# A change to a kernel

A Trainium2 kernel in raw Bass for eight cores. Each change is traced through the code before it is run; then its result is given, and at the end why.

## The inputs

From the reference program:

~~~python
kernel_name = 'mk_seq_postln_d1_jaxref_1024_1cb6d5'
def setup_inputs(seed: int = 0):
    np.random.seed(seed)
    _w = jnp.asarray
    def _L0_attn_setup():
        import jax, jax.numpy as jnp
        import numpy as np
        NUM_HEADS = 16
        key = jax.random.key(seed)
        kx, kq, kk, kv = jax.random.split(key, 4)
        N, S, D = (2, 4096, 1024)
        scale = 1.0 / np.sqrt(D)
        x = jax.random.normal(kx, (N, S, D), dtype=jnp.float32)
        Wq = jax.random.normal(kq, (D, D), dtype=jnp.float32) * scale
        Wk = jax.random.normal(kk, (D, D), dtype=jnp.float32) * scale
        Wv = jax.random.normal(kv, (D, D), dtype=jnp.float32) * scale
        return {'x': x, 'Wq': Wq, 'Wk': Wk, 'Wv': Wv}
    _L0_attn_in = _L0_attn_setup()
    def _L0_ffn_setup():
        import jax, jax.numpy as jnp
        import numpy as np
        HIDDEN = 1024
        NUM_EXPERTS = 16
        TOP_K = 6
        EPS = 1e-10
        key = jax.random.key(seed)
        k1, k2, k3, k4 = jax.random.split(key, 4)
        tokens = jax.random.normal(k1, (4, 2048, HIDDEN), dtype=jnp.float32)
        bound = 1.0 / np.sqrt(HIDDEN)
        router_w = jax.random.uniform(k2, (NUM_EXPERTS, HIDDEN), jnp.float32, -bound, bound)
        router_b = jax.random.uniform(k3, (NUM_EXPERTS,), jnp.float32, -bound, bound)
        expert_w = jax.random.normal(k4, (NUM_EXPERTS, HIDDEN, HIDDEN), dtype=jnp.float32) / np.sqrt(HIDDEN)
        return {'tokens': tokens, 'router_w': router_w, 'router_b': router_b, 'expert_w': expert_w}
    _L0_ffn_in = _L0_ffn_setup()
    _d = {
        "L0_attn_x": _L0_attn_in["x"],
        "L0_attn_Wq": _L0_attn_in["Wq"],
        "L0_attn_Wk": _L0_attn_in["Wk"],
        "L0_attn_Wv": _L0_attn_in["Wv"],
        "L0_ffn_router_w": _L0_ffn_in["router_w"],
        "L0_ffn_router_b": _L0_ffn_in["router_b"],
        "L0_ffn_expert_w": _L0_ffn_in["expert_w"],
    }
    _x0 = _d["L0_attn_x"]
    _d["L0_attn_x"] = jax.random.normal(jax.random.fold_in(jax.random.key(seed), 1), (4, 4096, 1024), dtype=_x0.dtype)
    del _x0
    return _d
~~~

## The kernel

This version passes the check below.

~~~python
import numpy as np
import ml_dtypes
import concourse.bass as bass
import concourse.mybir as mybir
from concourse.bass_utils import run_bass_kernel_spmd
dt = mybir.dt
AF = mybir.ActivationFunctionType
ALU = mybir.AluOpType
AX = mybir.AxisListType
BF16 = ml_dtypes.bfloat16
D = 1024
SQ = 4096
TOK = 2048
NE = 16
CH = 8
NPAIR = 8
NSEC = SQ // 512
NKC = SQ // 128
NQB = TOK // 256
NT = TOK // 128
WPB = NKC // 2
NWIN = NPAIR * NQB * WPB
EPS_LN = 1e-5
EPS_MOE = 1e-10
VW = 66
RING = 6
MM512 = 216.0
class Line:
    def __init__(self, sem):
        self.sem = sem
        self.n = 0
        self.fns = []
        self.passed = {}
    def do(self, fn):
        self.fns.append(fn)
    def tick(self, fn):
        self.n += 1
        self.fns.append(lambda e: fn(e).then_inc(self.sem, 1))
        return (self.sem, self.n)
    def wait(self, token):
        if token is None:
            return
        sem, v = token
        if self.passed.get(id(sem), 0) >= v:
            return
        self.passed[id(sem)] = v
        self.fns.append(lambda e: e.wait_ge(sem, v))
def build():
    nc = bass.Bass("TRN2", target_bir_lowering=False)
    d_xs = nc.dram_tensor("xs", [NSEC, 128, 4096], dt.float32, kind="ExternalInput").ap()
    d_xtm = nc.dram_tensor("xtm", [TOK, D], dt.float32, kind="ExternalInput").ap()
    d_wp = nc.dram_tensor("wp", [NPAIR, 128, 3072], dt.float32, kind="ExternalInput").ap()
    d_rw = nc.dram_tensor("rw", [128, CH * NE], dt.float32, kind="ExternalInput").ap()
    d_rb = nc.dram_tensor("rb", [128, 2 * NE], dt.float32, kind="ExternalInput").ap()
    d_ew = nc.dram_tensor("ew", [NE, 128, CH * D], dt.float32, kind="ExternalInput").ap()
    d_idb = nc.dram_tensor("idb", [128, 128], dt.bfloat16, kind="ExternalInput").ap()
    d_y = nc.dram_tensor("y", [TOK, D], dt.float32, kind="ExternalOutput").ap()
    cms = []
    def alloc(name, shape, dtype, psum=False):
        cm = nc.psum_tensor(name, shape, dtype) if psum else nc.sbuf_tensor(name, shape, dtype)
        cms.append(cm)
        return cm.__enter__()
    def mksem(name):
        cm = nc.semaphore(name)
        cms.append(cm)
        return cm.__enter__()
    idb = alloc("s_idb", [128, 128], dt.bfloat16)
    rwb = alloc("s_rwb", [128, CH * NE], dt.bfloat16)
    rb2 = alloc("s_rb2", [128, 2 * NE], dt.float32)
    XT = alloc("s_XT", [128, NSEC * 4096], dt.bfloat16)
    ACC = alloc("s_ACC", [128, NT * D], dt.float32)
    KV = alloc("s_KV", [128, 2 * (SQ + NKC * 2 * VW + TOK)], dt.bfloat16)
    WP = alloc("s_WP", [128, 2 * 3072], dt.bfloat16)
    PR = alloc("s_PR", [128, RING * 1024], dt.bfloat16)
    X1B = alloc("s_X1B", [128, 2 * D], dt.bfloat16)
    OB = alloc("s_OB", [128, 2 * 264], dt.float32)
    TMP = alloc("s_TMP", [128, 256], dt.float32)
    RZ = alloc("s_RZ", [128, 4], dt.float32)
    GT = alloc("s_GT", [128, NT * NE], dt.float32)
    EP2 = alloc("s_EP2", [128, NT], dt.float32)
    ST = alloc("s_ST", [128, 12], dt.float32)
    MV = alloc("s_MV", [128, NT * 2], dt.float32)
    LV = alloc("s_LV", [128, NT], dt.float32)
    RS = alloc("s_RS", [128, NT], dt.float32)
    LG = alloc("s_LG", [128, 32], dt.float32)
    EX = alloc("s_EX", [128, 32], dt.float32)
    SL = alloc("s_SL", [128, 32], dt.float32)
    M8 = alloc("s_M8", [128, 16], dt.float32)
    SM = alloc("s_SM", [128, 20], dt.float32)
    PS = alloc("s_PS", [128, 4096], dt.float32, psum=True)
    def bank(i, w=512):
        return PS[:, i * 512: i * 512 + w]
    def kt_buf(c):
        return KV[:, (c % 2) * SQ: (c % 2 + 1) * SQ]
    VOFF = 2 * SQ
    VSZ = NKC * 2 * VW
    def v_buf(c):
        return KV[:, VOFF + (c % 2) * VSZ: VOFF + (c % 2 + 1) * VSZ]
    QOFF = VOFF + 2 * VSZ
    def q_buf(c):
        return KV[:, QOFF + (c % 2) * TOK: QOFF + (c % 2 + 1) * TOK]
    def w_buf(c, m):
        o = (c % 2) * 3072 + m * 1024
        return WP[:, o: o + 1024]
    def xsec(s):
        return XT[:, s * 4096: (s + 1) * 4096]
    def acc(t, lo=0, hi=D):
        return ACC[:, t * D + lo: t * D + hi]
    X1T = XT[:, 0:NT * D]
    EWB = [XT[:, 16384:24576], XT[:, 24576:32768], KV[:, 0:8192], KV[:, 8192:16384]]
    gC = mksem("gC")
    gX = [mksem(f"gX{s}") for s in range(NSEC)]
    gW = [mksem("gW0"), mksem("gW1")]
    gE = [mksem(f"gE{i}") for i in range(4)]
    yA = [mksem(f"yA{i}") for i in range(NQB)]
    yO = mksem("yO")
    T = Line(mksem("tS"))
    V = Line(mksem("vS"))
    S = Line(mksem("sS"))
    G = Line(mksem("pS"))
    Y = Line(mksem("yS"))
    def load(line, dst, src, sem):
        line.do(lambda e: e.dma_start(out=dst, in_=src).then_inc(sem, 16))
    def vdrain():
        V.do(lambda v: v.drain())
    w_tok = {}
    x_tok = {}
    def load_w(c, gate=None):
        G.wait(gate)
        load(G, WP[:, (c % 2) * 3072: (c % 2 + 1) * 3072], d_wp[c], gW[c % 2])
        w_tok[c] = (gW[c % 2], 16 * (c // 2 + 1))
    load_w(0)
    for s in range(NSEC):
        load(G, xsec(s), d_xs[s], gX[s])
        x_tok[s] = (gX[s], 16)
    load_w(1)
    load(G, rwb[:, :], d_rw, gC)
    load(G, idb[:, :], d_idb, gC)
    load(G, rb2[:, :], d_rb, gC)
    const_tok = (gC, 48)
    x0_tok = {}
    Y.wait(x_tok[NSEC - 2])
    for t in range(NT):
        load(Y, acc(t), d_xtm[t * 128:(t + 1) * 128, :], yA[t // 2])
        x0_tok[t // 2] = (yA[t // 2], 32)
    V.do(lambda v: v.memset(KV[:, VOFF:VOFF + 2 * VSZ], 1.0))
    vdrain()
    free = {b: [] for b in range(8)}
    fill_banks = [[4, 5, 7]]
    fu = [0]
    k_tok, q_tok, v_tok = {}, {}, {}
    unfinished = [False]
    def claim(b):
        for tok in free[b]:
            T.wait(tok)
    def fill_bank():
        b = fill_banks[0][fu[0] % len(fill_banks[0])]
        fu[0] += 1
        claim(b)
        return b
    def unit_kq(c, s, m):
        b = fill_bank()
        T.wait(w_tok[c])
        T.wait(x_tok[s])
        for dc in range(CH):
            def mm(t, dc=dc):
                return t.matmul(bank(b), w_buf(c, m)[:, dc * 128:(dc + 1) * 128],
                                xsec(s)[:, dc * 512:(dc + 1) * 512],
                                start=(dc == 0), stop=(dc == CH - 1))
            unfinished[0] = dc < CH - 1
            if dc < CH - 1:
                T.do(mm)
            else:
                done = T.tick(mm)
            if dc < CH - 1:
                yield MM512
        V.wait(done)
        dst = (kt_buf(c) if m == 0 else q_buf(c))[:, s * 512:(s + 1) * 512]
        tok = V.tick(lambda v: v.tensor_copy(dst, bank(b)))
        free[b] = [tok]
        (k_tok if m == 0 else q_tok)[(c, s)] = tok
        yield MM512
    def unit_v(c, s):
        b = fill_bank()
        T.wait(w_tok[c])
        T.wait(x_tok[s])
        for tt in range(4):
            for dc in range(CH):
                def mm(t, dc=dc, tt=tt):
                    return t.matmul(
                        PS[:, b * 512 + tt * 128: b * 512 + (tt + 1) * 128],
                        xsec(s)[:, dc * 512 + tt * 128: dc * 512 + (tt + 1) * 128],
                        w_buf(c, 2)[:, dc * 128:(dc + 1) * 128],
                        start=(dc == 0), stop=(dc == CH - 1))
                if (tt, dc) != (3, CH - 1):
                    T.do(mm)
                else:
                    done = T.tick(mm)
                unfinished[0] = (tt, dc) != (3, CH - 1)
                if dc % 4 == 3 and unfinished[0]:
                    yield MM512
        V.wait(done)
        dst = v_buf(c).rearrange("p (k h w) -> p k h w", h=2, w=VW)[:, s * 4:(s + 1) * 4, :, 0:64]
        src = bank(b).rearrange("p (k h w) -> p k h w", h=2, w=64)
        tok = V.tick(lambda v: v.tensor_copy(dst, src))
        free[b] = [tok]
        v_tok[(c, s)] = tok
        yield MM512
    def run(unit):
        for _ in unit:
            pass
    act = {}
    pending = []
    credit = [0.0]
    def fill(ns):
        credit[0] = min(credit[0] + ns, 5 * MM512)
        while pending and credit[0] >= MM512 / 2:
            cost = next(pending[0], None)
            if cost is None:
                pending.pop(0)
                continue
            credit[0] -= cost
            if not unfinished[0]:
                break
    def settle():
        while unfinished[0]:
            next(pending[0])
    def need(table, key):
        while key not in table:
            if next(pending[0], None) is None:
                pending.pop(0)
        return table[key]
    def split(n):
        c, r = divmod(n, NQB * WPB)
        qb, w = divmod(r, WPB)
        return c, qb, 2 * w
    def slot_of(n):
        return n % 2 if n < WPB else n % 3
    def scores(n):
        c, qb, kc = split(n)
        i = slot_of(n)
        claim(2 * i)
        claim(2 * i + 1)
        T.wait(need(k_tok, (c, kc // 4)))
        T.wait(need(q_tok, (c, qb // 2)))
        for k in range(2):
            for h in range(2):
                def mm(t, h=h, k=k):
                    rows = slice(h * 64, (h + 1) * 64)
                    o = (2 * i + h) * 512 + k * 256
                    return t.matmul(PS[:, o:o + 256],
                                    kt_buf(c)[rows, (kc + k) * 128:(kc + k + 1) * 128],
                                    q_buf(c)[rows, qb * 256:(qb + 1) * 256],
                                    start=True, stop=True, tile_position=(h * 64, 0))
                if (k, h) == (1, 1):
                    done = T.tick(mm)
                else:
                    T.do(mm)
        S.wait(done)
        act[n] = S.tick(lambda s: s.activation(
            PR[:, (n % RING) * 1024:(n % RING + 1) * 1024],
            PS[:, i * 1024:(i + 1) * 1024], AF.Exp, bias=-3.0, scale=0.125))
        free[2 * i] = free[2 * i + 1] = [act[n]]
    def values(n):
        c, qb, kc = split(n)
        T.wait(act[n])
        T.wait(need(v_tok, (c, kc // 4)))
        if kc == 0:
            claim(6)
        for k in range(2):
            for h in range(2):
                for q in range(2):
                    def mm(t, h=h, q=q, k=k):
                        o = 6 * 512 + (h * 2 + q) * VW
                        p = (n % RING) * 1024 + h * 512 + k * 256 + q * 128
                        v0 = ((kc + k) * 2 + h) * VW
                        return t.matmul(PS[:, o:o + 65], PR[:, p:p + 128],
                                        v_buf(c)[:, v0:v0 + 65],
                                        start=(kc + k == 0 and h == 0 and q == 0),
                                        stop=(kc + k == NKC - 1), skip_group_check=True)
                    if kc + k == NKC - 1 and h == 1 and q == 1:
                        epilogue(c, qb, T.tick(mm))
                    else:
                        T.do(mm)
    epi_tok = {}
    def epilogue(c, qb, done):
        ob = OB[:, (qb % 2) * 264:(qb % 2 + 1) * 264]
        V.wait(done)
        tok = V.tick(lambda v: v.tensor_copy(
            ob.rearrange("p (g w) -> p g w", w=VW)[:, :, 0:65],
            bank(6, 264).rearrange("p (g w) -> p g w", w=VW)[:, :, 0:65]))
        free[6] = [tok]
        epi_tok[(c, qb)] = tok
        V.wait(x0_tok[qb])
        o = ob.rearrange("p (h q w) -> p h q w", h=2, w=VW)
        rz = RZ[:, :].rearrange("p (h q) -> p h q", h=2)
        tmp = TMP[:, :].rearrange("p (h q w) -> p h q w", h=2, w=64)
        a = ACC[:, qb * 2 * D:(qb + 1) * 2 * D].rearrange("p (q w) -> p q w", q=2)
        vdrain()
        V.do(lambda v: v.reciprocal(rz, o[:, :, :, 64]))
        vdrain()
        for h in range(2):
            V.do(lambda v, h=h: v.tensor_tensor(
                tmp[:, h], o[:, h, :, 0:64],
                rz[:, h].unsqueeze(2).to_broadcast([128, 2, 64]), ALU.mult))
        vdrain()
        for h in range(2):
            lo = (2 * c + h) * 64
            V.do(lambda v, h=h, lo=lo: v.tensor_tensor(
                a[:, :, lo:lo + 64], tmp[:, h], a[:, :, lo:lo + 64], ALU.add))
    x1_tok, x1t_tok, gate_tok, mv_tok, rs_tok = {}, {}, {}, {}, {}
    def mv(t, k):
        return MV[:, t * 2 + k: t * 2 + k + 1]
    def stats(t):
        vdrain()
        for k in range(2):
            V.do(lambda v, k=k: v.bn_stats(ST[:, k * 6:(k + 1) * 6], acc(t, k * 512, (k + 1) * 512)))
        vdrain()
        mv_tok[t] = V.tick(lambda v: v.bn_aggr(MV[:, t * 2: t * 2 + 2], ST[:, :]))
    def rstd(t, n):
        S.wait(mv_tok[t + n - 1])
        var = MV[:, t * 2:(t + n) * 2].rearrange("p (i k) -> p i k", k=2)[:, :, 1]
        S.do(lambda s: s.activation(LV[:, t:t + n], var, AF.Ln, bias=eps_ap[:, :], scale=1.0))
        S.do(lambda s: s.drain())
        tok = S.tick(lambda s: s.activation(RS[:, t:t + n], LV[:, t:t + n], AF.Exp,
                                            bias=0.0, scale=-0.5))
        for i in range(n):
            rs_tok[t + i] = tok
    eps_ap = alloc("s_eps", [128, 1], dt.float32)
    V.do(lambda v: v.memset(eps_ap[:, :], EPS_LN))
    def x1b(t):
        return X1B[:, (t % 2) * D:(t % 2 + 1) * D]
    def normal1(t):
        V.wait(rs_tok[t])
        V.wait(x1t_tok.get(t - 2))
        V.do(lambda v: v.tensor_scalar(x1b(t), acc(t), mv(t, 0), RS[:, t:t + 1],
                                       ALU.subtract, ALU.mult))
        x1_tok[t] = V.tick(lambda v: v.tensor_scalar(acc(t), acc(t), mv(t, 0), RS[:, t:t + 1],
                                                     ALU.subtract, ALU.mult))
    def turn1(t, half):
        T.wait(x1_tok[t])
        T.wait(const_tok)
        b = fill_bank()
        for cc in range(4):
            def mm(t_, cc=cc):
                d0 = (half * 4 + cc) * 128
                return t_.matmul(PS[:, b * 512 + cc * 128: b * 512 + (cc + 1) * 128],
                                 x1b(t)[:, d0:d0 + 128], idb[:, :], start=True, stop=True)
            if cc < 3:
                T.do(mm)
            else:
                done = T.tick(mm)
        V.wait(done)
        dst = X1T[:, t * D + half * 512: t * D + (half + 1) * 512]
        x1t_tok[t] = V.tick(lambda v: v.tensor_copy(dst, bank(b)))
        free[b] = [x1t_tok[t]]
    lg_tok = {}
    def logits(qb):
        b = fill_bank()
        T.wait(x1t_tok[qb * 2 + 1])
        for i in range(2):
            t = qb * 2 + i
            for dc in range(CH):
                def mm(t_, t=t, i=i, dc=dc):
                    return t_.matmul(PS[:, b * 512 + i * NE: b * 512 + (i + 1) * NE],
                                     X1T[:, t * D + dc * 128: t * D + (dc + 1) * 128],
                                     rwb[:, dc * NE:(dc + 1) * NE],
                                     start=(dc == 0), stop=(dc == CH - 1))
                if (i, dc) != (1, CH - 1):
                    T.do(mm)
                else:
                    done = T.tick(mm)
        V.wait(done)
        V.wait(const_tok)
        free[b] = [V.tick(lambda v: v.tensor_tensor(LG[:, :], bank(b, 2 * NE), rb2[:, :], ALU.add))]
        l3 = LG[:, :].rearrange("p (i e) -> p i e", i=2)
        vdrain()
        V.do(lambda v: v.reduce_max(SM[:, 0:2], l3, axis=AX.X))
        vdrain()
        lg_tok[qb] = V.tick(lambda v: v.tensor_tensor(
            l3, l3, SM[:, 0:2].unsqueeze(2).to_broadcast([128, 2, NE]), ALU.subtract))
    ex_tok = {}
    def router_exp(qb):
        S.wait(lg_tok[qb])
        ex_tok[qb] = S.tick(lambda s: s.activation(EX[:, :], LG[:, :], AF.Exp, bias=0.0, scale=1.0))
    def gating(qb):
        V.wait(ex_tok[qb])
        e3 = EX[:, :].rearrange("p (i e) -> p i e", i=2)
        s3 = SL[:, :].rearrange("p (i e) -> p i e", i=2)
        m3 = M8[:, :].rearrange("p (i k) -> p i k", i=2)
        def sm(k):
            return SM[:, k * 2:(k + 1) * 2]
        def wide(ap):
            return ap.unsqueeze(2).to_broadcast([128, 2, NE])
        V.do(lambda v: v.reduce_sum(sm(1), e3, axis=AX.X))
        for i in range(2):
            V.do(lambda v, i=i: v.max(M8[:, i * 8:(i + 1) * 8], EX[:, i * NE:(i + 1) * NE]))
        vdrain()
        V.do(lambda v: v.reciprocal(sm(2), sm(1)))
        V.do(lambda v: v.reduce_sum(sm(3), m3[:, :, 0:6], axis=AX.X))
        V.do(lambda v: v.tensor_tensor(s3, e3, m3[:, :, 5:6].to_broadcast([128, 2, NE]), ALU.is_ge))
        vdrain()
        V.do(lambda v: v.tensor_tensor(sm(4), sm(3), sm(2), ALU.mult))
        vdrain()
        V.do(lambda v: v.tensor_scalar(sm(5), sm(4), EPS_MOE, None, ALU.add))
        vdrain()
        V.do(lambda v: v.reciprocal(sm(6), sm(5)))
        vdrain()
        V.do(lambda v: v.tensor_tensor(sm(7), sm(4), sm(6), ALU.mult))
        V.do(lambda v: v.tensor_tensor(sm(8), sm(2), sm(6), ALU.mult))
        vdrain()
        V.do(lambda v: v.tensor_scalar(EP2[:, qb * 2:(qb + 1) * 2], sm(7), EPS_MOE, None, ALU.mult))
        V.do(lambda v: v.tensor_scalar(sm(9), sm(7), EPS_MOE, None, ALU.max))
        vdrain()
        V.do(lambda v: v.reciprocal(sm(1), sm(9)))
        vdrain()
        V.do(lambda v: v.tensor_tensor(sm(3), sm(8), sm(1), ALU.mult))
        vdrain()
        V.do(lambda v: v.tensor_tensor(e3, e3, wide(sm(3)), ALU.mult))
        vdrain()
        g3 = GT[:, qb * 32:(qb + 1) * 32].rearrange("p (i e) -> p i e", i=2)
        gate_tok[qb] = V.tick(lambda v: v.tensor_tensor(g3, s3, e3, ALU.mult))
        vdrain()
    e_tok = {}
    mm_end = {}
    eps_tok = {}
    early = set()
    def load_e(e, gate=None):
        G.wait(gate)
        load(G, EWB[e % 4], d_ew[e], gE[e % 4])
        e_tok[e] = (gE[e % 4], 16 * (e // 4 + 1))
    def gcol(e, t):
        return GT[:, t * NE + e: t * NE + e + 1]
    def expert_early(e, t):
        T.wait(e_tok[e])
        T.wait(x1t_tok[t])
        early.add((e, t))
        for jh in range(2):
            b = fill_bank()
            for dc in range(CH):
                def mm(t_, dc=dc, jh=jh, b=b):
                    return t_.matmul(bank(b), X1T[:, t * D + dc * 128: t * D + (dc + 1) * 128],
                                     EWB[e % 4][:, dc * D + jh * 512: dc * D + (jh + 1) * 512],
                                     start=(dc == 0), stop=(dc == CH - 1))
                unfinished[0] = dc < CH - 1
                if dc < CH - 1:
                    T.do(mm)
                else:
                    done = T.tick(mm)
                if dc < CH - 1:
                    yield MM512
            V.wait(done)
            a = acc(t, jh * 512, (jh + 1) * 512)
            free[b] = [V.tick(lambda v, a=a, b=b: v.scalar_tensor_tensor(
                a, bank(b), gcol(e, t), a, ALU.mult, ALU.add))]
            if jh == 1:
                eps_due.append((t, free[b][0]))
            yield MM512
    eps_due = []
    def add_eps(t, after):
        S.wait(after)
        eps_tok[t] = S.tick(lambda s: s.activation(acc(t), acc(t), AF.Identity,
                                                   bias=EP2[:, t:t + 1], scale=1.0))
    slots = [0]
    nslots = [3]
    def expert(e, t):
        i = slots[0] % nslots[0]
        slots[0] += 1
        o = i * 1024
        claim(2 * i)
        claim(2 * i + 1)
        T.wait(e_tok[e])
        T.wait(x1t_tok[t])
        for jh in range(2):
            for dc in range(CH):
                def mm(t_, dc=dc, jh=jh):
                    return t_.matmul(PS[:, o + jh * 512: o + (jh + 1) * 512],
                                     X1T[:, t * D + dc * 128: t * D + (dc + 1) * 128],
                                     EWB[e % 4][:, dc * D + jh * 512: dc * D + (jh + 1) * 512],
                                     start=(dc == 0), stop=(dc == CH - 1))
                if (jh, dc) != (1, CH - 1):
                    T.do(mm)
                else:
                    done = T.tick(mm)
        mm_end[e] = done
        V.wait(done)
        V.wait(gate_tok[t // 2])
        V.wait(eps_tok.get(t))
        tok = V.tick(lambda v: v.scalar_tensor_tensor(
            acc(t), PS[:, o:o + 1024], gcol(e, t), acc(t), ALU.mult, ALU.add))
        free[2 * i] = free[2 * i + 1] = [tok]
        if e == 0:
            add_eps(t, tok)
    def normal2(t):
        V.wait(rs_tok[t])
        o_tok = V.tick(lambda v: v.tensor_scalar(acc(t), acc(t), mv(t, 0), RS[:, t:t + 1],
                                                 ALU.subtract, ALU.mult))
        Y.wait(o_tok)
        load(Y, d_y[t * 128:(t + 1) * 128, :], acc(t), yO)
    later = {}
    def at(g, fn):
        later.setdefault(g, []).append(fn)
    def proj_units(c):
        return [u for s in range(NSEC) for u in
                ([unit_kq(c, s, 0), unit_v(c, s)] + ([unit_kq(c, s, 1)] if s < NQB // 2 else []))]
    per_pair = NQB * WPB
    last0 = (NPAIR - 1) * per_pair
    for qb in range(NQB - 1):
        base = (last0 + (qb + 1) * WPB) // 2 + 2
        for i in range(2):
            t = qb * 2 + i
            at(base + i, lambda t=t: stats(t))
            at(base + 3 + i, lambda t=t: normal1(t))
            at(base + 5 + i, lambda t=t: turn1(t, 0))
            at(base + 6 + i, lambda t=t: turn1(t, 1))
        at(base + 2, lambda qb=qb: rstd(qb * 2, 2))
        at(base + 8, lambda qb=qb: logits(qb))
        at(base + 9, lambda qb=qb: router_exp(qb))
        at(base + 10, lambda qb=qb: gating(qb))
        at(base + 11, lambda qb=qb: pending.extend(
            expert_early(0, t) for t in (qb * 2, qb * 2 + 1)))
    pending.extend(proj_units(0))
    todo = []
    for m in range(NWIN // 2):
        n = 2 * m
        c = n // per_pair
        r = n % per_pair
        if n == WPB:
            settle()
            fill_banks[0] = [7]
        if r == WPB * 2 and c == 0:
            while pending:
                run(pending.pop(0))
            pending.extend(proj_units(1))
        if r == 8 and 0 < c < NPAIR - 1:
            pending.extend(proj_units(c + 1))
        for k in range(2):
            scores(n + k)
            todo.append(n + k)
        ended = False
        while todo and todo[0] <= n - 2 and not (ended and todo[0] % WPB == 0):
            ended = todo[0] % WPB == WPB - 1
            values(todo.pop(0))
        fill(720.0 if c == 0 else 620.0)
        for fn in later.pop(m, []):
            settle()
            fn()
        if r == per_pair - 2 and c < NPAIR - 1:
            for unit in list(pending):
                run(unit)
            pending.clear()
            if c + 2 < NPAIR:
                load_w(c + 2, (T.sem, T.n))
            else:
                load_e(0, (T.sem, T.n))
                load_e(1)
    while todo:
        values(todo.pop(0))
    att_end = (T.sem, T.n)
    load_e(2, att_end)
    load_e(3)
    settle()
    rest = list(pending)
    pending.clear()
    for unit in rest:
        run(unit)
    for m in sorted(later):
        for fn in later.pop(m):
            fn()
    for unit in pending:
        run(unit)
    pending.clear()
    for t, tok in eps_due:
        add_eps(t, tok)
    head = [(e, t) for e in range(2) for t in range(14) if (e, t) not in early]
    def ahead():
        if head:
            expert(*head[0])
            early.add(head.pop(0))
    stats(14)
    stats(15)
    rstd(14, 2)
    ahead()
    normal1(14)
    normal1(15)
    ahead()
    for t in (14, 15):
        turn1(t, 0)
        ahead()
        turn1(t, 1)
    ahead()
    logits(7)
    router_exp(7)
    ahead()
    gating(7)
    ahead()
    nslots[0] = 4
    for e in range(NE):
        for t in range(NT):
            if (e, t) in early:
                continue
            expert(e, t)
            if e == NE - 1:
                stats(t)
                rstd(t, 1)
                if t > 0:
                    normal2(t - 1)
        if e == 1:
            load_e(4, mm_end[0])
        if e + 3 < NE and e >= 2:
            load_e(e + 3, mm_end[e - 1])
    normal2(NT - 1)
    Y.wait((yO, 16 * NT))
    G.wait((yO, 16 * NT))
    with nc.Block() as block:
        @block.sync
        def _(e):
            for fn in Y.fns:
                fn(e)
        @block.gpsimd
        def _(e):
            for fn in G.fns:
                fn(e)
        @block.tensor
        def _(e):
            for fn in T.fns:
                fn(e)
        @block.vector
        def _(e):
            for fn in V.fns:
                fn(e)
        @block.scalar
        def _(e):
            for fn in S.fns:
                fn(e)
    for cm in cms[::-1]:
        cm.__exit__(None, None, None)
    return nc
_NC = None
def kernel(L0_attn_x, L0_attn_Wq, L0_attn_Wk, L0_attn_Wv,
           L0_ffn_router_w, L0_ffn_router_b, L0_ffn_expert_w):
    global _NC
    x = np.ascontiguousarray(np.asarray(L0_attn_x, dtype=np.float32))
    def by_pair(w):
        wt = np.asarray(w, np.float32).T.reshape(CH, 128, NPAIR, 128)
        return wt.transpose(2, 1, 0, 3)
    wp = np.ascontiguousarray(np.stack(
        [by_pair(L0_attn_Wk), by_pair(L0_attn_Wq), by_pair(L0_attn_Wv)], axis=2
    ).reshape(NPAIR, 128, 3072))
    rw = np.ascontiguousarray(np.asarray(L0_ffn_router_w, np.float32).T.reshape(
        CH, 128, NE).transpose(1, 0, 2).reshape(128, CH * NE))
    rb = np.ascontiguousarray(np.broadcast_to(
        np.tile(np.asarray(L0_ffn_router_b, np.float32), 2), (128, 2 * NE)))
    ew = np.ascontiguousarray(np.asarray(L0_ffn_expert_w, np.float32).reshape(
        NE, CH, 128, D).transpose(0, 2, 1, 3).reshape(NE, 128, CH * D))
    idb = np.eye(128, dtype=BF16)
    in_maps = []
    for core in range(8):
        n, h = core // 2, core % 2
        own = x[n, h * TOK:(h + 1) * TOK]
        other = x[n, (1 - h) * TOK:(2 - h) * TOK]
        xa = np.concatenate([own, other], axis=0).reshape(NSEC, 512, CH, 128)
        in_maps.append({
            "xs": np.ascontiguousarray(xa.transpose(0, 3, 2, 1).reshape(NSEC, 128, 4096)),
            "xtm": np.ascontiguousarray(own),
            "wp": wp, "rw": rw, "rb": rb, "ew": ew, "idb": idb,
        })
    if _NC is None:
        _NC = build()
    res = run_bass_kernel_spmd(_NC, in_maps, core_ids=list(range(8)))
    out = np.concatenate([r["y"] for r in res.results], axis=0)
    return out.reshape(4, SQ, D)
~~~

## The check

Each version is built for the chip and then run in the instruction-level simulator with its race detector on. The run must end, and the outputs must be finite and agree with the reference within bounds. A version can fail by a data race, a semaphore race, a deadlock, NaN or inf, wrong values, a read of memory that it has not written, or a refusal by the build. The simulator fills memory that was never written with NaN and refuses most reads of bytes that still belong to an earlier tile. The race detector takes semaphore waits and drains, with what follows from them, as order. Queue order serves between TensorE's matmuls and transposes, except in the row-tile case below; on another engine it does not order a compute instruction's write after an earlier compute instruction's read, whatever the distance. It also counts as data races, when nothing orders them, two engines on one PSUM bank and 32-partition quadrant, reads included; two matmuls from different row tiles of one tiling mode into one bank and quadrant; and two Pool instructions in which different Q7 cores both read or both write the same 16 partitions, the cores being counted from each operand's start partition. A wait on an engine's compute instruction covers its earlier compute instructions. Most reads of SBUF or PSUM bytes last written under another tensor's name are refused, padding included.

## Change 1, to the kernel above

~~~diff
--- before.py
+++ after.py
@@ -19,12 +19,12 @@
 NQB = TOK // 256
 NT = TOK // 128
 WPB = NKC // 2
+LEAD = 3
 NWIN = NPAIR * NQB * WPB
 EPS_LN = 1e-5
 EPS_MOE = 1e-10
 VW = 66
 RING = 6
-MM512 = 216.0
 class Line:
     def __init__(self, sem):
         self.sem = sem
@@ -109,6 +109,7 @@
     X1T = XT[:, 0:NT * D]
     EWB = [XT[:, 16384:24576], XT[:, 24576:32768], KV[:, 0:8192], KV[:, 8192:16384]]
     gC = mksem("gC")
+    gK = mksem("gK")
     gX = [mksem(f"gX{s}") for s in range(NSEC)]
     gW = [mksem("gW0"), mksem("gW1")]
     gE = [mksem(f"gE{i}") for i in range(4)]
@@ -128,11 +129,16 @@
     def load_w(c, gate=None):
         G.wait(gate)
         load(G, WP[:, (c % 2) * 3072: (c % 2 + 1) * 3072], d_wp[c], gW[c % 2])
-        w_tok[c] = (gW[c % 2], 16 * (c // 2 + 1))
-    load_w(0)
+        for m in range(3):
+            w_tok[(c, m)] = (gW[c % 2], 16 * (c // 2 + 1))
+    load(G, WP[:, 0:1024], d_wp[0][:, 0:1024], gK)
+    w_tok[(0, 0)] = (gK, 16)
     for s in range(NSEC):
         load(G, xsec(s), d_xs[s], gX[s])
         x_tok[s] = (gX[s], 16)
+        if s == 0:
+            load(G, WP[:, 1024:3072], d_wp[0][:, 1024:3072], gW[0])
+            w_tok[(0, 1)] = w_tok[(0, 2)] = (gW[0], 16)
     load_w(1)
     load(G, rwb[:, :], d_rw, gC)
     load(G, idb[:, :], d_idb, gC)
@@ -146,7 +152,7 @@
     V.do(lambda v: v.memset(KV[:, VOFF:VOFF + 2 * VSZ], 1.0))
     vdrain()
     free = {b: [] for b in range(8)}
-    fill_banks = [[4, 5, 7]]
+    fill_banks = [[7, 2, 3]]
     fu = [0]
     k_tok, q_tok, v_tok = {}, {}, {}
     unfinished = [False]
@@ -160,7 +166,7 @@
         return b
     def unit_kq(c, s, m):
         b = fill_bank()
-        T.wait(w_tok[c])
+        T.wait(w_tok[(c, m)])
         T.wait(x_tok[s])
         for dc in range(CH):
             def mm(t, dc=dc):
@@ -173,16 +179,16 @@
             else:
                 done = T.tick(mm)
             if dc < CH - 1:
-                yield MM512
+                yield 1
         V.wait(done)
         dst = (kt_buf(c) if m == 0 else q_buf(c))[:, s * 512:(s + 1) * 512]
         tok = V.tick(lambda v: v.tensor_copy(dst, bank(b)))
         free[b] = [tok]
         (k_tok if m == 0 else q_tok)[(c, s)] = tok
-        yield MM512
+        yield 1
     def unit_v(c, s):
         b = fill_bank()
-        T.wait(w_tok[c])
+        T.wait(w_tok[(c, 2)])
         T.wait(x_tok[s])
         for tt in range(4):
             for dc in range(CH):
@@ -198,30 +204,30 @@
                     done = T.tick(mm)
                 unfinished[0] = (tt, dc) != (3, CH - 1)
                 if dc % 4 == 3 and unfinished[0]:
-                    yield MM512
+                    yield 1
         V.wait(done)
         dst = v_buf(c).rearrange("p (k h w) -> p k h w", h=2, w=VW)[:, s * 4:(s + 1) * 4, :, 0:64]
         src = bank(b).rearrange("p (k h w) -> p k h w", h=2, w=64)
         tok = V.tick(lambda v: v.tensor_copy(dst, src))
         free[b] = [tok]
         v_tok[(c, s)] = tok
-        yield MM512
+        yield 1
     def run(unit):
         for _ in unit:
             pass
     act = {}
     pending = []
-    credit = [0.0]
-    def fill(ns):
-        credit[0] = min(credit[0] + ns, 5 * MM512)
-        while pending and credit[0] >= MM512 / 2:
-            cost = next(pending[0], None)
-            if cost is None:
+    def fill(steps):
+        while pending and steps > 0:
+            if next(pending[0], None) is None:
                 pending.pop(0)
                 continue
-            credit[0] -= cost
+            steps -= 1
             if not unfinished[0]:
                 break
+    def next_up(units):
+        i = 1 if unfinished[0] else 0
+        pending[i:i] = units
     def settle():
         while unfinished[0]:
             next(pending[0])
@@ -230,14 +236,16 @@
             if next(pending[0], None) is None:
                 pending.pop(0)
         return table[key]
-    def split(n):
-        c, r = divmod(n, NQB * WPB)
-        qb, w = divmod(r, WPB)
-        return c, qb, 2 * w
+    order = [(0, qb, 4 * s + 2 * k) for s in range(NSEC) for qb in range(LEAD) for k in range(2)]
+    order += [(c, qb, 2 * w) for c in range(NPAIR) for qb in range(NQB) for w in range(WPB)
+              if c > 0 or qb >= LEAD]
+    NLEAD = LEAD * WPB
     def slot_of(n):
-        return n % 2 if n < WPB else n % 3
+        return n % 2 if n < NLEAD + 2 else (n - NLEAD - 2) % 3
+    def acc_bank(c, qb):
+        return (6, 4, 5)[qb] if c == 0 and qb < LEAD else 6
     def scores(n):
-        c, qb, kc = split(n)
+        c, qb, kc = order[n]
         i = slot_of(n)
         claim(2 * i)
         claim(2 * i + 1)
@@ -262,16 +270,17 @@
             PS[:, i * 1024:(i + 1) * 1024], AF.Exp, bias=-3.0, scale=0.125))
         free[2 * i] = free[2 * i + 1] = [act[n]]
     def values(n):
-        c, qb, kc = split(n)
+        c, qb, kc = order[n]
         T.wait(act[n])
         T.wait(need(v_tok, (c, kc // 4)))
+        ab = acc_bank(c, qb)
         if kc == 0:
-            claim(6)
+            claim(ab)
         for k in range(2):
             for h in range(2):
                 for q in range(2):
                     def mm(t, h=h, q=q, k=k):
-                        o = 6 * 512 + (h * 2 + q) * VW
+                        o = ab * 512 + (h * 2 + q) * VW
                         p = (n % RING) * 1024 + h * 512 + k * 256 + q * 128
                         v0 = ((kc + k) * 2 + h) * VW
                         return t.matmul(PS[:, o:o + 65], PR[:, p:p + 128],
@@ -286,10 +295,11 @@
     def epilogue(c, qb, done):
         ob = OB[:, (qb % 2) * 264:(qb % 2 + 1) * 264]
         V.wait(done)
+        ab = acc_bank(c, qb)
         tok = V.tick(lambda v: v.tensor_copy(
             ob.rearrange("p (g w) -> p g w", w=VW)[:, :, 0:65],
-            bank(6, 264).rearrange("p (g w) -> p g w", w=VW)[:, :, 0:65]))
-        free[6] = [tok]
+            bank(ab, 264).rearrange("p (g w) -> p g w", w=VW)[:, :, 0:65]))
+        free[ab] = [tok]
         epi_tok[(c, qb)] = tok
         V.wait(x0_tok[qb])
         o = ob.rearrange("p (h q w) -> p h q w", h=2, w=VW)
@@ -350,11 +360,18 @@
                 T.do(mm)
             else:
                 done = T.tick(mm)
+        unfinished[0] = False
         V.wait(done)
         dst = X1T[:, t * D + half * 512: t * D + (half + 1) * 512]
         x1t_tok[t] = V.tick(lambda v: v.tensor_copy(dst, bank(b)))
         free[b] = [x1t_tok[t]]
+        yield 1
     lg_tok = {}
+    ex_tok = {}
+    later = {}
+    step = [0]
+    def at(m, fn):
+        later.setdefault(m, []).append(fn)
     def logits(qb):
         b = fill_bank()
         T.wait(x1t_tok[qb * 2 + 1])
@@ -372,6 +389,8 @@
                     done = T.tick(mm)
         V.wait(done)
         V.wait(const_tok)
+        V.wait(ex_tok[qb - 1] if qb else None)
+        assert qb == 0 or qb - 1 in gate_tok
         free[b] = [V.tick(lambda v: v.tensor_tensor(LG[:, :], bank(b, 2 * NE), rb2[:, :], ALU.add))]
         l3 = LG[:, :].rearrange("p (i e) -> p i e", i=2)
         vdrain()
@@ -379,7 +398,12 @@
         vdrain()
         lg_tok[qb] = V.tick(lambda v: v.tensor_tensor(
             l3, l3, SM[:, 0:2].unsqueeze(2).to_broadcast([128, 2, NE]), ALU.subtract))
-    ex_tok = {}
+        if qb < NQB - 1:
+            at(step[0] + 3, lambda: router_exp(qb))
+            at(step[0] + 4, lambda: gating(qb))
+            at(step[0] + 6, lambda: pending.extend(
+                expert_early(0, t) for t in (qb * 2, qb * 2 + 1)))
+        yield 1
     def router_exp(qb):
         S.wait(lg_tok[qb])
         ex_tok[qb] = S.tick(lambda s: s.activation(EX[:, :], LG[:, :], AF.Exp, bias=0.0, scale=1.0))
@@ -448,14 +472,14 @@
                 else:
                     done = T.tick(mm)
                 if dc < CH - 1:
-                    yield MM512
+                    yield 1
             V.wait(done)
             a = acc(t, jh * 512, (jh + 1) * 512)
             free[b] = [V.tick(lambda v, a=a, b=b: v.scalar_tensor_tensor(
                 a, bank(b), gcol(e, t), a, ALU.mult, ALU.add))]
             if jh == 1:
                 eps_due.append((t, free[b][0]))
-            yield MM512
+            yield 1
     eps_due = []
     def add_eps(t, after):
         S.wait(after)
@@ -497,9 +521,6 @@
                                                  ALU.subtract, ALU.mult))
         Y.wait(o_tok)
         load(Y, d_y[t * 128:(t + 1) * 128, :], acc(t), yO)
-    later = {}
-    def at(g, fn):
-        later.setdefault(g, []).append(fn)
     def proj_units(c):
         return [u for s in range(NSEC) for u in
                 ([unit_kq(c, s, 0), unit_v(c, s)] + ([unit_kq(c, s, 1)] if s < NQB // 2 else []))]
@@ -510,27 +531,24 @@
         for i in range(2):
             t = qb * 2 + i
             at(base + i, lambda t=t: stats(t))
-            at(base + 3 + i, lambda t=t: normal1(t))
-            at(base + 5 + i, lambda t=t: turn1(t, 0))
-            at(base + 6 + i, lambda t=t: turn1(t, 1))
-        at(base + 2, lambda qb=qb: rstd(qb * 2, 2))
-        at(base + 8, lambda qb=qb: logits(qb))
-        at(base + 9, lambda qb=qb: router_exp(qb))
-        at(base + 10, lambda qb=qb: gating(qb))
-        at(base + 11, lambda qb=qb: pending.extend(
-            expert_early(0, t) for t in (qb * 2, qb * 2 + 1)))
-    pending.extend(proj_units(0))
+            at(base + 4 + i, lambda t=t: normal1(t))
+        at(base + 3, lambda qb=qb: rstd(qb * 2, 2))
+        at(base + 7, lambda qb=qb: next_up(
+            [turn1(qb * 2 + i, half) for i in range(2) for half in range(2)] + [logits(qb)]))
+    pending.extend([unit_kq(0, 0, 0), unit_kq(0, 0, 1), unit_v(0, 0), unit_kq(0, 1, 0),
+                    unit_v(0, 1), unit_kq(0, 1, 1)])
+    pending.extend(u for s in range(2, NSEC) for u in (unit_kq(0, s, 0), unit_v(0, s)))
+    pending.extend(unit_kq(0, s, 1) for s in range(2, NQB // 2))
+    for _ in range(3):
+        run(pending.pop(0))
+    fill_banks[0] = [7]
     todo = []
     for m in range(NWIN // 2):
+        step[0] = m
         n = 2 * m
         c = n // per_pair
         r = n % per_pair
-        if n == WPB:
-            settle()
-            fill_banks[0] = [7]
-        if r == WPB * 2 and c == 0:
-            while pending:
-                run(pending.pop(0))
+        if n == NLEAD + WPB:
             pending.extend(proj_units(1))
         if r == 8 and 0 < c < NPAIR - 1:
             pending.extend(proj_units(c + 1))
@@ -538,12 +556,14 @@
             scores(n + k)
             todo.append(n + k)
         ended = False
-        while todo and todo[0] <= n - 2 and not (ended and todo[0] % WPB == 0):
-            ended = todo[0] % WPB == WPB - 1
+        while todo and todo[0] <= n - 2:
+            c_, qb_, kc_ = order[todo[0]]
+            if ended and kc_ == 0:
+                break
+            ended = kc_ == NKC - 2
             values(todo.pop(0))
-        fill(720.0 if c == 0 else 620.0)
+        fill(8 if n < NLEAD else 4 if c == 0 else 3)
         for fn in later.pop(m, []):
-            settle()
             fn()
         if r == per_pair - 2 and c < NPAIR - 1:
             for unit in list(pending):
@@ -564,12 +584,13 @@
     pending.clear()
     for unit in rest:
         run(unit)
-    for m in sorted(later):
-        for fn in later.pop(m):
-            fn()
-    for unit in pending:
-        run(unit)
-    pending.clear()
+    while later:
+        while later:
+            for fn in later.pop(min(later)):
+                fn()
+        for unit in list(pending):
+            run(unit)
+        pending.clear()
     for t, tok in eps_due:
         add_eps(t, tok)
     head = [(e, t) for e in range(2) for t in range(14) if (e, t) not in early]
@@ -585,11 +606,11 @@
     normal1(15)
     ahead()
     for t in (14, 15):
-        turn1(t, 0)
+        run(turn1(t, 0))
         ahead()
-        turn1(t, 1)
+        run(turn1(t, 1))
     ahead()
-    logits(7)
+    run(logits(7))
     router_exp(7)
     ahead()
     gating(7)
~~~

### Trace

1. The diff, hunk by hunk.
 - Constants: adds `LEAD = 3`, drops `MM512`.
 - Semaphores: adds `gK`. `w_tok` is keyed by `(c, m)`. The first weight load splits into WP columns 0:1024 (`gK`) and 1024:3072 (`gW[0]`).
 - `fill_banks` starts as `[7, 2, 3]`. Yields become 1, and `fill` counts steps. `next_up` inserts at the front of `pending`.
 - `split` becomes the table `order`; `slot_of` is changed and `acc_bank` is new. Values and epilogue use bank `ab` (6, 4 or 5).
 - `turn1` and `logits` become generators. `logits` adds a wait on `ex_tok[qb-1]` and an assert, and schedules `router_exp`, `gating` and the early experts.
 - The main loop drops two settles. The tail loops until `later` is empty.

2. Weights. `gK` gets 16 from one DMA. `gW[0]` gets 16 from the second piece and 16 more from `load_w(2)`, whose token is 16*(2//2+1) = 32. Can the wait for 16 on `gW[0]` be met by the later load? `load_w(2)` is issued after `G.wait((T.sem, T.n))` at the end of pair 0, and TensorE has passed `gW[0] >= 16` in `unit_kq(0,0,1)` by then. Pair 0's units with m=0 wait on `gK`; its units with m=1 and m=2 wait on `gW[0]`. The two pieces cover 3072 columns without overlap. They cast from fp32 to bf16 on the gpsimd queue, where the Trainium skill's DMA page places casts. Closed.

3. The table. The lead part holds 8*3*2 = 48 entries, with kc = 4s+2k from 0 to 30. The rest is 1024-48. Pair 0 fills n = 0..127, so `n // per_pair` still gives the right pair. NLEAD = 48. No caller of `split`, `credit` or `MM512` is left.

4. First trips. Three units run in banks 7, 2 and 3, then the list is `[7]`. scores(0) uses banks 0 and 1. scores(1) claims 2 and 3, whose `free` tokens are the VectorE copies of those units. scores(4) is qb 2 and needs q section 1, so `need` runs the K, V and Q units of section 1 in bank 7, each waiting for that bank's last copy. `need` stops with the token set and `unfinished` false.

5. Do accumulators in banks 4 and 5 meet score slot 2? `slot_of` gives n%2 up to n = 49, then 50→0, 51→1, 52→2, which is banks 4 and 5. The last lead windows are 43 (qb 0), 45 (qb 1) and 47 (qb 2). Trip n=46 issues values 43 and 44, trip n=48 issues 45 and 46, and trip n=50 issues 47 and breaks at 48, where kc is 0. scores(52) therefore finds `free[4]` and `free[5]` holding both epilogue copies and claims them. values(48) claims bank 6 after the copy made by 43. Closed by `free[ab] = [tok]`.

6. Accumulation flags. The PSUM page states that `first_mm` clears the written bits of one bank over the quadrants written. Each lead block owns its bank and starts only on its first matmul, so interleaving three blocks does not clear another's bits. The four groups inside a bank use disjoint columns. Scores from row tiles 0 and 64 still go to banks 2i and 2i+1.

7. PR ring. scores(n+1) overwrites the slot of values(n-5). Before trip n, values through n-4 are issued, or through n-4 minus one at a block edge, since the break leaves one. At n=52, slots of 46 and 47 are reused and both are already issued. The activation waits for the scores matmul, which TensorE runs after those values. Closed.

8. Three epilogues now come close together. OB half 0 is written by qb 0 and again by qb 2. The drains of qb 0 after its multiplies and all those of qb 1 stand between. RZ and TMP are rewritten only after drains of the following epilogue. `x0_tok` is a DMA wait that depends only on input loads, so no cycle arises.

9. K/V/Q buffers. Pair 1's units start at n=64 into the unused halves. Q sections 2 and 3 precede them in `pending`, and `need` at n=64 reaches them. Later pairs start at r=8, when the former pair's scores and values are issued; each copy waits for a TensorE tick after those reads. Each pair end but the last runs all pending units before the weight or expert load is gated.

10. Can the assert `qb - 1 in gate_tok` fail? base(qb) = 458+8qb, so `next_up` runs at 465+8qb, after that trip's fill. `fill` stops after any finished step, so each trip takes one turn. For qb 0: turns at 466..469, logits at 470, exp at 473, gating at 474, experts queued at 476. For qb 1: `next_up` at 473, turns 474..477, logits at 478, with gating(0) present. Trips 479, 480 and 481 issue 3+3+2 steps of an expert half, finishing it exactly. `next_up(2)` at 481 thus inserts at 0: turns 482..485, logits at 486, gating(1) at 482. The period of 8 is 5 trips of turns and logits plus 3 for an expert half. logits(5) lands at 510, gating(4) at 506. The assert holds.

11. X1B reuse. normal1(t+2) runs at 470+8qb and 471+8qb, and the turns of that slot were issued at 466..469+8qb. So `x1t_tok.get(t-2)` is the second half's token rather than None or the first half's. The last in the loop, normal1(12) and normal1(13) at 510 and 511, follow turns 10 and 11 at 506..509.

12. Shared router scratch. LG is rewritten after `V.wait(ex_tok[qb-1])`. EX is rewritten by ScalarE after `lg_tok[qb]`, which VectorE ticks after gating(qb-1). SM, M8 and SL are separated by gating's drains and its final drain. Early experts are queued only after their gating, so GT exists and is drained.

13. Are the removed settles missed? Functions in `later` now issue only VectorE and ScalarE work or edit `pending`. With a unit half issued, `next_up` would insert behind it; turns and logits always run whole. A two-half expert displaced between halves takes its bank afresh for the second half.

14. Tail. After trip 511, one expert half is unfinished; `settle` completes it and the rest run. `later` then holds 513 (`next_up(6)`, router_exp(5)), 514 (gating(5)) and 516 (experts 10 and 11). The pending run issues turns 12 and 13 and logits(6) with gate 5 present, which adds 514, 515 and 517. The outer loop takes them, issuing gating(6) and experts 12 and 13. logits(7) then finds gate 6. `add_eps` waits on each second half's token, and bank 7 is claimed when `nslots` becomes 4.

15. Waits refer to tokens already emitted, so no cycle over semaphores forms. The riskiest new access is scores(52) writing banks 4 and 5 after the lead accumulators; `free[ab] = [tok]` with `claim(2 * i)` and `claim(2 * i + 1)` closes it. The tight assert on gating holds by four trips. No fault was found, so a pass is forecast.

Verdict before the run: it passes the check (chance of passing: 91 in 100).

### Result

The version passed the check.

## Why change 1 passed

A near version failed with a data race:

~~~text
RaceCondition: Single-core race (core 0)
WRITE(s_LG) without proper synchronization with prior op READ(s_LG) which is Activation instruction #1044, but this WRITE is only synchronized with Activation instructions through #1043.
Prior Instruction I-25381 : ACT Activation out=[dt.float32@s_EX_set:[[32, 128], [1, 32]]] in=[dt.float32@s_LG_set:[[32, 128], [1, 32]], 0, 1, 0] func=ActivationFunctionType.Exp  update:S[sS]++1
Current Instruction I-22553 : DVE TensorTensor out=[dt.float32@s_LG_set:[[32, 128], [1, 32]]] in=[dt.float32@s_PS_set+3584:[[4096, 128], [1, 32]], dt.float32@s_rb2_set:[[32, 128], [1, 32]]] op=AluOpType.add  update:S[vS]++1
~~~

From that version to this one:

~~~diff
--- before.py
+++ after.py
@@ -368,4 +368,5 @@
         yield 1
     lg_tok = {}
+    ex_tok = {}
     later = {}
     step = [0]
@@ -389,4 +390,6 @@
         V.wait(done)
         V.wait(const_tok)
+        V.wait(ex_tok[qb - 1] if qb else None)
+        assert qb == 0 or qb - 1 in gate_tok
         free[b] = [V.tick(lambda v: v.tensor_tensor(LG[:, :], bank(b, 2 * NE), rb2[:, :], ALU.add))]
         l3 = LG[:, :].rearrange("p (i e) -> p i e", i=2)
@@ -402,5 +405,4 @@
                 expert_early(0, t) for t in (qb * 2, qb * 2 + 1)))
         yield 1
-    ex_tok = {}
     def router_exp(qb):
         S.wait(lg_tok[qb])
@@ -584,6 +586,7 @@
         run(unit)
     while later:
-        for fn in later.pop(min(later)):
-            fn()
+        while later:
+            for fn in later.pop(min(later)):
+                fn()
         for unit in list(pending):
             run(unit)
~~~

The shared router scratch `LG` could most easily have broken. `logits(qb)` overwrites it on VectorE while ScalarE may still read it in `router_exp(qb-1)`. By code, this is held by the wait that begins `gating(qb-1)`, which the assert requires before `logits(qb)`; `V.wait(ex_tok[qb - 1] if qb else None)` then finds its value already in `passed` and emits nothing. In the loop, gating, which begins with `V.wait(ex_tok[qb])`, comes four trips before the next logits.

The near version lacked the wait and the assert in `logits` and ran the pending units after each single key of `later`. Key 513 holds `next_up` for qb 6 and `router_exp(5)`; `gating(5)` sits at 514. `logits(6)` was therefore emitted between them, with no VectorE wait on that exp.

The message names the write to `s_LG` by the add and the read by the Exp into `s_EX`. Its #1044 likely is `router_exp(5)`: 1024 attention exps, 14 rstd activations and 6 router exps. #1043 would then be the last attention exp, window 1023 at trip 511, since the last rstd runs at trip 509. TensorE waits for it in `values(1023)`, and VectorE follows through its later waits on TensorE.

Now the inner `while later:` empties 513, 514 and 516 first, so the wait in `gating(5)` orders the write, and the assert holds too. The rule comes from the message and the stated check: a cross-engine write after a read needs a wait. The original kernel ran its leftovers in key order, gating before the next logits. Either edit alone is not run.

On a chip. No chip run of this version is shown, and a pass in the simulator leaves that open.

The trace in hindsight. The forecast was right. Steps 10 and 14 decided it: they showed gating, which begins with the wait on the exp, placed before each logits, tail included.

Step 4 is false: "`need` run the K, V and Q units of section 1". The fills of trips 0 and 1 issue K and V, eight steps each, so `need` runs only Q.

Step 9 is false: "`need` at n=64 reaches them". One unit finishes per trip, Q sections 2 and 3 by trips 14 and 15 (n=30), so the table already holds them.

Step 15 ranked banks 4 and 5 as riskiest; the near version's run points to `LG`. The pass settles the assert and the handover of those banks in the simulator.

To carry over. When steps with fixed trip numbers become queued units, replay the leftover loop after the last trip key by key, and check that each rewrite of shared scratch waits for the other engine's last read.
